# A change to a kernel

A Trainium2 kernel in Tile for eight cores. Each change is traced through the code before it is run; then its result is given, and at the end why.

## The inputs

From the reference program:

~~~python
kernel_name = 'mk_perceiver_d1_seqx_r2_40a6de'
~~~

The reference program's inputs, by name, type and shape, before any split over the cores:

~~~text
x: bfloat16 [4, 128, 512]
ctx_1024: bfloat16 [4, 2048, 512]
L0_xattn_Wq: bfloat16 [512, 512]
L0_xattn_bq: bfloat16 [512]
L0_xattn_Wk: bfloat16 [512, 512]
L0_xattn_bk: bfloat16 [512]
L0_xattn_Wv: bfloat16 [512, 512]
L0_xattn_bv: bfloat16 [512]
L0_xattn_Wo: bfloat16 [512, 512]
L0_xattn_bo: bfloat16 [512]
L0_attn_Wq: bfloat16 [512, 512]
L0_attn_Wk: bfloat16 [512, 512]
L0_attn_Wv: bfloat16 [512, 512]
L0_attn_Eq: bfloat16 [129, 32]
L0_attn_Ek: bfloat16 [129, 32]
L0_attn_Ev: bfloat16 [129, 32]
L0_ffn_Wq: bfloat16 [512, 512]
L0_ffn_bq: bfloat16 [512]
L0_ffn_Wk: bfloat16 [512, 512]
L0_ffn_bk: bfloat16 [512]
L0_ffn_Wv: bfloat16 [512, 512]
L0_ffn_bv: bfloat16 [512]
L0_ffn_Wp: bfloat16 [512, 512]
L0_ffn_bp: bfloat16 [512]
L0_ffn_Wr: bfloat16 [15, 512]
L0_ffn_br: bfloat16 [15]
L0_ffn_Ws: bfloat16 [2, 512]
L0_ffn_bs: bfloat16 [2]
L0_ffn_temperature: bfloat16 [16, 1, 1]
L0_ffn_query_embedding: bfloat16 [16, 1, 32]
~~~

## The kernel

This version passes the check below. Parts that the changes do not touch are left out, as marked.

~~~python
import math
import concourse.bass as bass
import concourse.tile as tile
from concourse import mybir
from concourse.kernels.custom_comms.mesh import tile_mesh_allgather_device
BF = mybir.dt.bfloat16
F32 = mybir.dt.float32
ALU = mybir.AluOpType
ACT = mybir.ActivationFunctionType
AX = mybir.AxisListType
GROUPS = [list(range(8))]
BAD_BELOW = 32768.0
SC = 1.0 / math.sqrt(32.0)
def input_shard_spec():
    return {
        "x": (("core_a", "core_b"), None, None),
        "ctx_1024": (None, ("core_a", "core_b", "hbm"), None),
        "L0_attn_Wq": (None, "hbm"),
        "L0_attn_Wk": (None, "hbm"),
        "L0_attn_Wv": (None, "hbm"),
    }
def kernel(tc, ins, outs):
    nc = tc.nc
    PE, DVE, SA, PO, SP = nc.tensor, nc.vector, nc.scalar, nc.gpsimd, nc.sync
# ... lines 25 to 29 left out
    def alltoall(cc, sem, dst, src):
        cc.remote_dma_broadcast_einops(dst[:], src[:].rearrange("p b h g q -> p (b h) (g q)"), remote_sem=sem,
                                       rearrange="R p S f -> S p R f")
        cc.wait_inc(sem, 16, acquire=[dst[:]])
    with tc.sbuf_pool(name="const", bufs=1) as cp, \
# ... lines 35 to 38 left out
        class Late:
            after = None
            def dma_start(self, **kw):
                d = nc.sync.dma_start(**kw)
                tc.add_manual_dep(d.ins, self.after, mybir.DependencyInfo(mybir.DependencyClass.Sync,
                                                                          mybir.DependencyReason.SCHED_ONLY))
                return d
        LT = Late()
        def load_w(name, cols=512, eng=SP):
            t = cp.tile([128, 4, cols], BF, name=name + "_sb")
            eng.dma_start(out=t[:], in_=ins[name].rearrange("(c p) n -> p c n", p=128))
            return t
        def load_bc(name, n, parts=128, eng=SP):
            t = cp.tile([parts, n], BF, name=name + "_bc")
            eng.dma_start(out=t[:], in_=ins[name].rearrange("(o n) -> o n", o=1).to_broadcast([parts, n]))
            return t
        def load_pp(name, eng=SP):
            t = cp.tile([128, 4], BF, name=name + "_pp")
            with nc.allow_non_contiguous_dma(reason="bias"):
                eng.dma_start(out=t[:], in_=ins[name].rearrange("(c p) -> p c", p=128))
            return t
        xb_sb = cp.tile([128, 512], BF, name="xb_sb")
        SP.dma_start(out=xb_sb[:], in_=xf_d)
        nc.scalar.preload_act_table_set("natural_log_exp_and_others")
        ctx_sb = s1.tile([128, 8, 512], BF, name="ctx_sb")
# ... lines 64 to 66 left out
        wk_x = cp.tile([128, 4, 512], BF, name="wk_x")
# ... lines 68 to 74 left out
        bk_x = cp.tile([128, 4], F32, name="bk_xf")
        zer = cp.tile([128, 512], BF, name="zer")
        DVE.memset(zer[:], 0.0)
        repl = cp.tile([128, 4, 4, 32], BF, name="repl")
        qb = cp.tile([128, 4, 2, 32, 4], BF, name="qb")
        kb = cp.tile([128, 4, 2, 32, 4], BF, name="kb")
        onb = cp.tile([128, 4], BF, name="onb")
        v2 = cp.tile([128, 8, 33], BF, name="v2")
        v3 = cp.tile([128, 16, 33], BF, name="v3")
        idh = cp.tile([128, 64], BF, name="idh")
        blk = cp.tile([128, 128], BF, name="blk")
        qz = cp.tile([128, 4, 2, 128], BF, name="qz")
        epst = cp.tile([128, 1], F32, name="epst")
        PO.memset(epst[:], 1e-5)
        ident = cp.tile([128, 128], BF, name="ident")
# ... lines 90 to 93 left out
        selk = cp.tile([128, 256], BF, name="selk")
        selk1 = cp.tile([1, 256], BF, name="selk1")
        selq = cp.tile([128, 256], BF, name="selq")
        selq1 = cp.tile([1, 256], BF, name="selq1")
# ... lines 98 to 121 left out
        ev_d = nc.dram_tensor("ev_ext", [256, 32], BF)
        evt = cp.tile([128, 128, 32], BF, name="evt")
        ones1 = cp.tile([1, 128], BF, name="ones1")
        PO.memset(ones1[:], 1.0)
        def layernorm(dst, src, n, eng=DVE):
            st = dp.tile([128, 6], F32, name="ln_st")
            mv = dp.tile([128, 2], F32, name="ln_mv")
            rs = dp.tile([128, 1], F32, name="ln_rs")
            DVE.bn_stats(out=st[:n], in_=src)
            DVE.bn_aggr(out=mv[:n], in_=st[:n])
            SA.activation(out=rs[:n], in_=mv[:n, 1:2], func=ACT.Ln, bias=epst[:n])
            SA.activation(out=rs[:n], in_=rs[:n], func=ACT.Exp, scale=-0.5)
            DVE.tensor_scalar(out=dst, in0=src, scalar1=mv[:n, 0:1], scalar2=rs[:n], op0=ALU.subtract, op1=ALU.mult)
        def inv_std(mv):
            rs = dp.tile([128, 1], F32, name="ln_rs")
            dg = dp.tile([128, 128], BF, name="ln_dg")
            SA.activation(out=rs[:], in_=mv[:, 1:2], func=ACT.Ln, bias=epst[:])
            SA.activation(out=rs[:], in_=rs[:], func=ACT.Exp, scale=-0.5)
            SA.activation(out=dg[:], in_=ident[:], func=ACT.Copy, scale=rs[:])
            return dg
        def transpose_scaled(pool, names, xc, dg, dst):
            pts = [pool.tile([128, 2, 128], F32, name=n) for n in names]
            for c in range(4):
                PE.matmul(pts[c // 2][:, c % 2, :], lhsT=xc[:, c * 128:(c + 1) * 128], rhs=dg[:], start=c % 2 == 0,
                          stop=True, skip_group_check=True)
            DVE.tensor_copy(out=dst[:, 0:2, :], in_=pts[0][:])
            SA.copy(out=dst[:, 2:4, :], in_=pts[1][:])
        osb = [cp.tile([128, 4, 2, 4, 64], BF, name="osb%d" % k) for k in range(2)]
        orx = [cp.tile([128, 8, 256], BF, name="orx%d" % k) for k in range(2)]
        evn = [0]
        def evac(out, in_):
            evn[0] += 1
            if evn[0] % 2:
                SA.copy(out=out, in_=in_)
            else:
                DVE.tensor_copy(out=out, in_=in_)
        with tc.psum_pool(name="ps1", bufs=3) as pp, tc.psum_pool(name="ps1s", bufs=2) as sp_, \
                tc.psum_pool(name="ps1d", bufs=1) as dpp:
            wm = pp.tile([128, 512], F32, name="pa")
            for j in range(8):
                PE.matmul(wm[:], lhsT=zer[:, 0:128], rhs=zer[:], start=True, stop=True)
            ctxT = s1.tile([128, 4, 8, 128], BF, name="ctxT")
            def ctx_transpose(t):
                if t in (2, 3):
                    pt = sp_.tile([128, 16, 128], BF, name="s")[:, 0:4]
                else:
                    pt = pp.tile([128, 4, 128], BF, name="pa")
                for c in range(4):
                    PE.transpose(out=pt[:, c, :], in_=ctx_sb[:, t, c * 128:(c + 1) * 128], identity=ident[:])
                (SA.copy if t in (0, 2, 5, 7) else DVE.tensor_copy)(out=ctxT[:, :, t, :], in_=pt[:, :, :])
            xn = s1.tile([128, 512], BF, name="xn")
            layernorm(xn[:], xb_sb[:], 128)
            for t in range(4):
                ctx_transpose(t)
            xnT = s1.tile([128, 4, 64], BF, name="xnT")
            pt = pp.tile([128, 4, 64], F32, name="pa")
            for c in range(4):
                PE.matmul(pt[:, c, :], lhsT=xn[:, c * 128:(c + 1) * 128], rhs=idh[:], start=c == 0, stop=True,
                          skip_group_check=True)
            DVE.tensor_copy(out=xnT[:], in_=pt[:])
            SA.copy(out=bk_x[:], in_=bk_xb[:])
            kT = s1.tile([128, 4, 8, 128], BF, name="kT")
            def kproj(kc, m):
                ps = pp.tile([128, 512], F32, name="pa")
                for c in range(4):
                    PE.matmul(ps[:], lhsT=wk_x[:, c, m * 128:(m + 1) * 128],
                              rhs=ctxT[:, c, kc * 4:(kc + 1) * 4, :], start=c == 0, stop=c == 3)
                dst = kT[:, m, kc * 4:(kc + 1) * 4, :].rearrange("p b k -> p (b k)")
                if (m == 0 and kc == 0) or m % 2 and (kc or m == 1):
                    SA.activation(out=dst, in_=ps[:], func=ACT.Identity, bias=bk_x[:, m:m + 1], scale=1.0)
                else:
                    DVE.tensor_scalar(out=dst, in0=ps[:], scalar1=bk_x[:, m:m + 1], scalar2=None, op0=ALU.add)
            kproj(0, 0)
            ps = pp.tile([128, 4, 64], F32, name="pa")
# ... lines 196 to 200 left out
            qT = s1.tile([128, 4, 64], BF, name="qT")
            qdone = DVE.tensor_add(out=qT[:], in0=ps[:], in1=bq_x[:].unsqueeze(2).to_broadcast([128, 4, 64]))
            qall = cp.tile([128, 8, 256], BF, name="qall")
# ... lines 204 to 206 left out
            ekq = cp.tile([128, 64], BF, name="ekq")
            ekq1 = cp.tile([1, 64], BF, name="ekq1")
# ... lines 209 to 214 left out
            ev = cp.tile([128, 32], BF, name="ev")
            ev1 = cp.tile([1, 32], BF, name="ev1")
# ... lines 217 to 225 left out
            bk_fb = cp.tile([128, 4], BF, name="bk_fb")
            qe = cp.tile([128, 4], BF, name="qe")
            temp = cp.tile([128, 4], BF, name="temp")
# ... lines 229 to 236 left out
            brs = cp.tile([1, 17], BF, name="brs")
            LT.dma_start(out=brs[:, 0:15], in_=ins["L0_ffn_br"].rearrange("(o n) -> o n", o=1))
            LT.dma_start(out=brs[:, 15:17], in_=ins["L0_ffn_bs"].rearrange("(o n) -> o n", o=1))
            wrs = cp.tile([17, 512], BF, name="wrs")
            LT.dma_start(out=wrs[0:15, :], in_=ins["L0_ffn_Wr"][:, :])
            LT.dma_start(out=wrs[15:17, :], in_=ins["L0_ffn_Ws"][:, :])
            v = s1.tile([128, 8, 512], BF, name="v")
            def vproj(t):
                ps = pp.tile([128, 512], F32, name="pa")
                for c in range(4):
                    PE.matmul(ps[:], lhsT=ctxT[:, c, t, :], rhs=wv_x[:, c, :], start=c == 0, stop=c == 3)
                DVE.tensor_add(out=v[:, t, :], in0=ps[:], in1=bv_x[:])
            Eall = s1.tile([128, 4 * 4096 + 512], BF, name="Eall")
            E = [Eall[:, u * 4096:(u + 1) * 4096].rearrange("p (t i m b q) -> p t i m b q", t=4, i=2, m=2, b=4)
# ... lines 251 to 253 left out
            def scores(i):
# ... lines 255 to 257 left out
                s = sp_.tile([128, 2, 2, 4, 64], F32, name="s")
# ... lines 259 to 261 left out
                if i < 14:
                    eh = dp.tile([128, 512], BF, name="eh%d" % (i % 2))
# ... lines 264 to 266 left out
            def quarter(i):
                if i >= 14:
                    eh = dp.tile([128, 512], BF, name="eh%d" % (i % 2))
                    DVE.tensor_add(out=eh[:], in0=et[i][:, 0:512], in1=et[i][:, 512:1024])
                    et[i] = eh
                eg = dp.tile([128, 256], BF, name="eg")
                DVE.tensor_add(out=eg[:], in0=et[i][:, 0:256], in1=et[i][:, 256:512])
                et[i] = eg
            def density(i):
                u, t = divmod(i, 4)
                n = 4
                if t == 0:
                    dens[u] = dpp.tile([128, 64], F32, name="den_ps")
                for j in range(n):
                    PE.matmul(dens[u][:], lhsT=ident[:], rhs=et[i][:, j * 64:(j + 1) * 64],
                              start=(t == 0 and j == 0), stop=(t == 3 and j == n - 1))
                if t == 3 and u < 3:
                    norm(u)
            ones_need = cp.tile([1, 1], F32, name="ones_need")
            PO.memset(ones_need[:], BAD_BELOW)
            onesc = cp.tile([128, 1], F32, name="onesc")
            PO.memset(onesc[:], 1.0)
            okf = cp.tile([128, 4, 64], F32, name="okf")
            def score_mm(s, u, t):
                qh, kc = divmod(u, 2)
                mp, ip = divmod(t, 2)
                for mm in range(2):
                    m = mp * 2 + mm
                    for b in range(4):
                        for j in range(2):
                            r = 32 * (ip * 2 + j)
                            PE.matmul(s[:, j, mm, b, :], lhsT=kT[r:r + 32, m, kc * 4 + b, :],
                                      rhs=qall[r:r + 32, b * 2 + qh, m * 64:(m + 1) * 64],
                                      start=(mm == 0 and b == 0), stop=True, skip_group_check=True)
            def flags(u, rb):
                f = okf[:, u, :]
                if u == 3:
                    DVE.tensor_scalar(out=f, in0=rb[:, 0, :], scalar1=1e-30, scalar2=None, op0=ALU.is_ge)
                    DVE.scalar_tensor_tensor(out=f, in0=rb[:, 0, :], scalar=1e25, in1=f, op0=ALU.is_le, op1=ALU.mult)
                    return
                lo = dp.tile([128, 64], F32, name="flo")
                PO.tensor_scalar(out=lo[:], in0=rb[:, 0, :], scalar1=1e-30, scalar2=None, op0=ALU.is_ge)
                PO.tensor_scalar(out=f, in0=rb[:, 0, :], scalar1=1e25, scalar2=None, op0=ALU.is_le)
                PO.tensor_mul(out=f, in0=f, in1=lo[:])
            def verdict():
                fc = pp.tile([1, 256], F32, name="pa")
                PE.matmul(fc[:], lhsT=onesc[:], rhs=okf[:].rearrange("p k q -> p (k q)"), start=True, stop=True)
                return fc
            def decide(fc):
                cnt = cp.tile([1, 1], F32, name="cnt")
                bad = cp.tile([1, 1], mybir.dt.int32, name="bad")
                junk = cp.tile([1, 256], F32, name="junk")
                SA.activation(out=junk[:], in_=fc[:], func=ACT.Identity, accum_out=cnt[:])
                SA.activation(out=bad[:], in_=cnt[:], func=ACT.Relu, scale=-1.0, bias=ones_need[0:1, :])
                return bad
            def guard(bad):
                reg = nc.values_load(bad[0:1, 0:1], min_val=0, max_val=2 ** 31 - 1)
                with tc.If(reg != 0, preferred_fallthrough_block=False):
                    safe()
            sf = s1.tile([128, 4, 64], F32, name="sf")
            qm = s1.tile([128, 4, 64], BF, name="qm")
            mxs = s1.tile([128, 4, 64], F32, name="mxs")
            dsm = s1.tile([128, 4, 64], F32, name="dsm")
            red = s1.tile([128, 64], F32, name="red")
            def safe():
                kTf = kT[:].rearrange("p m t k -> p (m t k)")
                qf = qall[:].rearrange("p r f -> p (r f)")
                vf = v[:].rearrange("p t n -> p (t n)")
                of = osb[0][:].rearrange("p b h g q -> p (b h g q)")
                pf = [pos[bp][:].rearrange("p b m q -> p (b m q)") for bp in range(2)]
                mf = mxs[:].rearrange("p k q -> p (k q)")
                df = dsm[:].rearrange("p k q -> p (k q)")
                def heads(off):
                    return Eall[:, bass.ds(off, 2048)].rearrange("p (i y) -> p i y", i=4)[:, :, 0:64]
                def four(n):
                    qh, kc, m, b = n // 32, (n // 16) % 2, (n // 4) % 4, n % 4
                    for i in range(4):
                        r = slice(32 * i, 32 * i + 32)
                        DVE.tensor_copy(out=qm[r, i, :], in_=qf[r, bass.ds(b * 512 + m * 64 + qh * 256, 64)])
                    PE.matmul(s[:].rearrange("p i q -> p (i q)"),
                              lhsT=kTf[:, bass.ds(m * 1024 + kc * 512 + b * 128, 128)],
                              rhs=qm[:].rearrange("p i q -> p (i q)"), start=True, stop=True)
                s = pp.tile([128, 4, 64], F32, name="pa")
                DVE.memset(mxs[:], -3e38)
                DVE.memset(dsm[:], 0.0)
                DVE.memset(qm[:], 0.0)
                with tc.For_i(0, 64) as n:
                    mx = mf[:, bass.ds((n // 16) * 64, 64)]
                    four(n)
                    DVE.tensor_reduce(out=red[:], in_=s[:].rearrange("p i q -> p q i"), axis=AX.X, op=ALU.max)
                    DVE.tensor_max(out=mx, in0=mx, in1=red[:])
                with tc.For_i(0, 64) as n:
                    mx = mf[:, bass.ds((n // 16) * 64, 64)]
                    dn = df[:, bass.ds((n // 16) * 64, 64)]
                    off = (n // 16) * 4096 + ((n // 8) % 2) * 2048 + ((n // 4) % 2) * 256 + (n % 4) * 64
                    four(n)
                    DVE.tensor_sub(out=sf[:], in0=s[:], in1=mx.unsqueeze(1).to_broadcast([128, 4, 64]))
                    SA.activation(out=sf[:], in_=sf[:], func=ACT.Exp, scale=SC)
                    DVE.tensor_copy(out=heads(off), in_=sf[:])
                    DVE.tensor_reduce(out=red[:], in_=sf[:].rearrange("p i q -> p q i"), axis=AX.X, op=ALU.add)
                    DVE.tensor_add(out=dn, in0=dn, in1=red[:])
                DVE.reciprocal(out=dsm[:], in_=dsm[:])
                for u in range(4):
                    e = Eall[:, u * 4096:(u + 1) * 4096].rearrange("p (n q) -> p n q", q=64)
                    DVE.tensor_mul(out=e, in0=e, in1=dsm[:, u:u + 1, :].to_broadcast([128, 64, 64]))
                with tc.For_i(0, 16) as n:
                    m, b = n // 4, n % 4
                    po = s
                    for kc in range(2):
                        PE.matmul(po[:], lhsT=vf[:, bass.ds(b * 512 + m * 128 + kc * 2048, 128)],
                                  rhs=heads((m // 2) * 2048 + (m % 2) * 256 + b * 64 + kc * 4096),
                                  start=kc == 0, stop=kc == 1)
                    for i in range(4):
                        r = slice(32 * i, 32 * i + 32)
                        SA.copy(out=of[r, bass.ds(b * 512 + m * 64, 64)], in_=po[r, i, :])
                DVE.tensor_copy(out=osb[0][:, :, 1], in_=osb[0][:, :, 0])
                with tc.For_i(0, 8) as n:
                    m, b = n // 2, n % 2
                    for bp in range(2):
                        PE.matmul(s[:], lhsT=vf[:, bass.ds(b * 512 + m * 128 + bp * 1024, 128)],
                                  rhs=heads((m // 2) * 2048 + (m % 2) * 256 + b * 64 + bp * 128 + 8192),
                                  start=True, stop=True)
                        for i in range(4):
                            r = slice(32 * i, 32 * i + 32)
                            SA.copy(out=pf[bp][r, bass.ds(b * 256 + m * 64, 64)], in_=s[r, i, :])
            def norm(u):
                rb = dp.tile([128, 1, 64], BF, name="rb%d" % (u % 2))
                with nc.allow_low_precision(reason="attention weights are bf16"):
                    DVE.reciprocal(out=rb[:, 0, :], in_=dens[u][:])
                flags(u, rb)
                for t in range(4):
                    muls.append((E[u][:, t].rearrange("p i m b q -> p (i m b) q"), rb))
            muls = []
            def mul(n, eng=DVE, at=0):
                for _ in range(n):
                    e, rb = muls.pop(at)
                    eng.tensor_mul(out=e, in0=e, in1=rb[:].to_broadcast([128, 16, 64]))
            pos = {}
            def pv(qh, g, kcs):
                if kcs[0] == 0:
                    pos[g] = pp.tile([128, 2, 4, 64], F32, name="pa")
                po = pos[g]
                for kc in kcs:
                    for o in range(2):
                        for n in range(4):
                            b, m = (g * 2 + o, n) if qh else (n, g * 2 + o)
                            for i in range(4):
                                h = m * 4 + i
                                PE.matmul(po[32 * i:32 * i + 32, o, n, :],
                                          lhsT=v[:, kc * 4 + b, h * 32:h * 32 + 32],
                                          rhs=E[qh * 2 + kc][:, m // 2 * 2 + i // 2, i % 2, m % 2, b, :],
                                          start=(kc == 0 and o == 0 and n == 0), stop=True, skip_group_check=True)
                if kcs[-1] and not qh:
                    SA.copy(out=osb[0][:, :, 0, g * 2:g * 2 + 2].rearrange("p b m q -> p m b q"), in_=po[:])
            def pv_out(bp):
                dst = osb[1][:, bp * 2:bp * 2 + 2, 0]
                (DVE.tensor_copy if bp else SA.copy)(out=dst, in_=pos[bp][:])
            def twin(qh, bp):
                src, dst = (osb[qh][:, bp * 2:bp * 2 + 2, h] for h in range(2))
                (DVE.tensor_copy if qh and bp else SA.copy)(out=dst, in_=src)
            wfT = {n: cp.tile([128, 4, 512], BF, name="wfT_" + n) for n in "qkvp"}
            wrsT = cp.tile([128, 4, 17], BF, name="wrsT")
            def wprep(n, c, act=None, pool=None, name="pa"):
                pt = pool.tile([128, 512] if name != "s" else [128, 2048], BF, name=name)[:, 0:512]
                for o in range(4):
                    PE.transpose(out=pt[:, o * 128:(o + 1) * 128], in_=wf[n][:, o, c * 128:(c + 1) * 128],
                                 identity=ident[:])
                if act == "later":
                    return lambda: SA.copy(out=wfT[n][:, c, :], in_=pt)
                if act:
                    SA.copy(out=wfT[n][:, c, :], in_=pt)
                elif act is False:
                    DVE.tensor_copy(out=wfT[n][:, c, :], in_=pt)
                else:
                    evac(wfT[n][:, c, :], pt)
            csc = cp.tile([128, 4], F32, name="csc")
            bk_f = cp.tile([128, 4], F32, name="bk_f")
            def softplus():
                sp0 = cp.tile([128, 4], F32, name="sp0")
                sp1 = cp.tile([128, 4], F32, name="sp1")
                SA.activation(out=sp0[:], in_=temp[:], func=ACT.Abs)
                SA.activation(out=sp1[:], in_=sp0[:], func=ACT.Exp, scale=-1.0)
                SA.activation(out=sp0[:], in_=sp1[:], func=ACT.Ln, bias=1.0)
                DVE.scalar_tensor_tensor(out=sp1[:], in0=temp[:], scalar=0.0, in1=sp0[:], op0=ALU.max, op1=ALU.add)
                DVE.tensor_scalar(out=csc[:], in0=sp1[:], scalar1=SC, scalar2=None, op0=ALU.mult)
                DVE.tensor_mul(out=bk_f[:], in0=bk_fb[:], in1=csc[:])
            def wrprep(pp):
                pt = pp.tile([128, 4, 32], BF, name="p_c")
                for c in range(4):
                    PE.transpose(out=pt[:, c, 0:17], in_=wrs[:, c * 128:(c + 1) * 128], identity=ident[0:17, 0:17])
                SA.copy(out=wrsT[:], in_=pt[:, :, 0:17])
            tabs = cp.tile([128, 3, 256], BF, name="tabs")
            tab0 = cp.tile([32, 3, 256], BF, name="tab0")
            eqr = cp.tile([32, 256], BF, name="eqr")
            tab_d = nc.dram_tensor("tab_d", [3, 32, 256], BF)
            post = cp.tile([128, 128], BF, name="post")
            def tables(pp):
                both = pp.tile([128, 2, 512], F32, name="s")
                pe_, pq_ = both[0:64, 0, 0:256], both[0:32, 1, 0:256]
                PE.matmul(pe_, lhsT=ekq[:], rhs=selk[:], start=True, stop=False)
                PE.matmul(pe_, lhsT=ekq1[:], rhs=selk1[:], start=False, stop=True)
                PE.matmul(pq_, lhsT=ekq[:, 32:64], rhs=selq[:], start=True, stop=False)
                PE.matmul(pq_, lhsT=ekq1[:, 32:64], rhs=selq1[:], start=False, stop=True)
                SA.copy(out=tab0[:, 0, :], in_=both[0:32, 0, 0:256])
                SA.copy(out=eqr[:], in_=both[32:64, 0, 0:256])
                SA.copy(out=tab0[:, 1, :], in_=pq_)
                DVE.tensor_mul(out=tab0[:, 2, :], in0=eqr[:], in1=tab0[:, 0, :])
                SP.dma_start(out=tab_d.rearrange("t d y -> d t y"), in_=tab0[:])
                for a in range(4):
                    SP.dma_start(out=tabs[32 * a:32 * a + 32, :, 3:256],
                                 in_=bass.AP(tab_d[:, :, :].tensor, a, [[256, 32], [8192, 3], [1, 253]]))
            def value_table(pp):
                pv_ = pp.tile([128, 2, 32], F32, name="p_l1")
                for j in range(2):
                    PE.matmul(pv_[:, j, :], lhsT=selk[:, j * 128:(j + 1) * 128], rhs=ev[:], start=j == 0, stop=False,
                              skip_group_check=True)
                    PE.matmul(pv_[:, j, :], lhsT=selk1[:, j * 128:(j + 1) * 128], rhs=ev1[:], start=False, stop=True,
                              skip_group_check=True)
                def out():
                    evx = cp.tile([128, 2, 32], BF, name="evx")
                    SA.copy(out=evx[:], in_=pv_[:])
                    SP.dma_start(out=ev_d.rearrange("(j p) d -> p j d", p=128), in_=evx[:])
                    SP.dma_start(out=evt[:].rearrange("p l d -> p (l d)"),
                                 in_=bass.AP(ev_d[:, :].tensor, 0, [[32, 128], [1, 4096]]))
                return out
            for m in range(1, 4):
                kproj(0, m)
            with tc.collective(replica_groups=GROUPS, shared_outs=[o[:] for o in orx], sems=2) as cc:
                fill = {0: [lambda t=t: ctx_transpose(t) for t in range(4, 8)],
                        1: [lambda: kproj(1, 0), lambda: kproj(1, 1)], 2: [lambda: kproj(1, 2), lambda: kproj(1, 3)]}
                for t in range(4):
                    fill[3 + t] = [lambda t=t: vproj(2 * t), lambda t=t: vproj(2 * t + 1)]
                fill[7] = [lambda: pv(0, 0, (0, 1)), lambda: pv(0, 1, (0, 1))]
                for p in range(8):
                    scores(2 * p)
                    scores(2 * p + 1)
                    if p < 7 and p > 0:
                        quarter(2 * p - 2)
                        quarter(2 * p - 1)
                    for j, f in enumerate(fill[p]):
                        if p >= 3 and p < 7 and j == 0:
                            mul(1)
                        f()
                        if p < 7 and p > 0 and j == 0:
                            density(2 * p - 2)
                            density(2 * p - 1)
                    if p >= 3 and p < 7:
                        mul(1)
                mul(1, PO, 1)
                for i in range(12, 15):
                    quarter(i)
                quarter(15)
                mul(1)
                for i in range(12, 16):
                    density(i)
                norm(3)
                mul(1, PO, 2)
                wprep("q", 0, True, pp, "pa")
                twin(0, 0)
                twin(0, 1)
                wm = sp_.tile([128, 2, 512], F32, name="s")
                for j in range(3):
                    PE.matmul(wm[:, 0], lhsT=zer[:, 0:128], rhs=zer[:], start=True, stop=True)
                fc = verdict()
                mul(2)
                bad = decide(fc)
                pv(1, 0, (0,))
                pv(1, 1, (0,))
                mul(3)
                wprep("q", 1, True, sp_, "s")
                wprep("q", 2, True, sp_, "s")
                guard(bad)
                alltoall(cc, cc.sems[0], orx[0], osb[0])
                wm = pp.tile([128, 512], F32, name="pa")
                PE.matmul(wm[:], lhsT=zer[:, 0:128], rhs=zer[:], start=True, stop=True)
                pv(1, 0, (1,))
                pv(1, 1, (1,))
                pv_out(0)
                pv_out(1)
                twin(1, 0)
                twin(1, 1)
                tables(sp_)
                for j in range(4):
                    PE.matmul(wm[:], lhsT=zer[:, 0:128], rhs=zer[:], start=True, stop=True)
                alltoall(cc, cc.sems[1], orx[1], osb[1])
        s1_cm.__exit__(None, None, None)
        wp_cm = tc.sbuf_pool(name="work", bufs=1)
        wp = wp_cm.__enter__()
        x1 = wp.tile([128, 512], F32, name="x1")
        aout = wp.tile([128, 256], BF, name="aout")
        with tc.psum_pool(name="ps2", bufs=1) as pp:
            x1p = pp.tile([128, 512], F32, name="p_c")
            PE.matmul(x1p[:], lhsT=ident[:], rhs=xb_sb[:], start=True, stop=False)
            PE.matmul(x1p[:], lhsT=ones1[:], rhs=bo_x[0:1, :], start=False, stop=False)
            oT = wp.tile([128, 4, 128], BF, name="oT")
            osum = [pp.tile([128, 4, 64], F32, name=n) for n in ("p_a", "p_b")]
            def add_heads(qh):
                for r in range(8):
                    PE.matmul(osum[qh][:].rearrange("p g q -> p (g q)"), lhsT=ident[:], rhs=orx[qh][:, r, :],
                              start=r == 0, stop=r == 7)
                DVE.tensor_copy(out=oT[:, :, qh * 64:(qh + 1) * 64], in_=osum[qh][:])
            softplus()
            add_heads(0)
            add_heads(1)
            wprep("k", 0, True, pp, "p_l1")
            wprep("k", 1, True, pp, "p_r0")
            for c in range(4):
                PE.matmul(x1p[:], lhsT=oT[:, c, :], rhs=wo_x[:, c, :], start=False, stop=c == 3)
            x1c = wp.tile([128, 512], BF, name="x1c")
            st = wp.tile([128, 6], F32, name="st1")
            mv = wp.tile([128, 2], F32, name="mv1")
            DVE.bn_stats(out=st[:], in_=x1p[:])
            DVE.bn_aggr(out=mv[:], in_=st[:])
            wprep("k", 2, True, pp, "p_r1")
            dg = inv_std(mv)
            DVE.tensor_scalar(out=x1c[:], in0=x1p[:], scalar1=mv[:, 0:1], scalar2=None, op0=ALU.subtract)
            k3 = wprep("k", 3, "later", pp, "p_r0")
            vt = value_table(pp)
            wm = pp.tile([128, 512], F32, name="p_r1")
            for j in range(3):
                PE.matmul(wm[:], lhsT=zer[:, 0:128], rhs=zer[:], start=True, stop=True)
            x1T = wp.tile([128, 4, 128], BF, name="x1T")
            transpose_scaled(pp, ("p_a", "p_l0"), x1c, dg, x1T)
            vt()
            k3()
            for j in range(2):
                PE.matmul(wm[:], lhsT=zer[:, 0:128], rhs=zer[:], start=True, stop=True)
            qn = wp.tile([128, 2, 128], BF, name="qn")
            kn = wp.tile([128, 2, 128], BF, name="kn")
            for (w, dst, nm) in ((wq_a, qn, "p_b"), (wk_a, kn, "p_w")):
                ps = pp.tile([128, 2, 128], F32, name=nm)
                for m in range(2):
                    for c in range(4):
                        PE.matmul(ps[:, m, :], lhsT=w[:, c, m * 128:(m + 1) * 128], rhs=x1T[:, c, :],
                                  start=(m == 0 and c == 0), stop=c == 3, skip_group_check=True)
                if dst is qn:
                    DVE.tensor_copy(out=dst[:], in_=ps[:])
                else:
                    SA.copy(out=dst[:], in_=ps[:])
            for i in range(4):
                r = slice(32 * i, 32 * i + 32)
                PO.tensor_copy(out=qz[r, i], in_=qn[r])
            for (src, dst, nm) in ((qn, qb, "p_r"), (kn, kb, "p_l")):
                ps = [pp.tile([128, 2, 2, 128], F32, name=nm + "%d" % j) for j in range(2)]
                for i in range(4):
                    PE.matmul(ps[i // 2][:, i % 2].rearrange("p m l -> p (m l)"), lhsT=repl[:, i].rearrange("p g d -> p (g d)"),
                              rhs=src[:].rearrange("p m l -> p (m l)"), start=i % 2 == 0, stop=True, skip_group_check=True)
                for g in range(4):
                    r = slice(32 * g, 32 * g + 32)
                    for j in range(2):
                        o = dst[r, 3 - g, j].rearrange("p n h -> p h n")
                        i_ = ps[j][r].rearrange("p i m (n g) -> p (i m) n g", g=4)[:, :, :, 3 - g]
                        (SA.copy if j else DVE.tensor_copy)(out=o, in_=i_)
            pp_ = pp.tile([128, 128], F32, name="p_a")
            for n in range(32):
                PE.matmul(pp_[:, 4 * n:4 * n + 4], lhsT=tabs[:, 2, 127 - 4 * n:255 - 4 * n], rhs=onb[:], start=n == 0,
                          stop=True, skip_group_check=True)
            DVE.tensor_copy(out=post[:], in_=pp_[:])
            lg = [pp.tile([128, 128, 4], F32, name=n) for n in ("p_b", "p_w")]
            for k in range(2):
                for h in range(4):
                    PE.matmul(lg[k][:, :, h], lhsT=qz[:, (4 * k + h) // 2, h % 2, :], rhs=kn[:, h % 2, :],
                              start=h == 0, stop=False, skip_group_check=True)
            rk_ps = [pp.tile([128, 64, 8], F32, name="p_r%d" % j) for j in range(2)]
            for n in range(32):
                l = 4 * (n % 16)
                PE.matmul(rk_ps[n // 16][:, l:l + 4, :], lhsT=tabs[:, 0, 127 - 4 * n:255 - 4 * n], rhs=qb[:, :, :, n, :],
                          start=n % 16 == 0, stop=True, skip_group_check=True)
            for k in range(2):
                PE.matmul(lg[k][:], lhsT=post[:], rhs=ident[:].unsqueeze(2).to_broadcast([128, 128, 4]),
                          start=False, stop=False, skip_group_check=True)
            rk = [wp.tile([128, 8, 64], BF, name="rk%d" % j) for j in range(2)]
            for j in range(2):
                (SA.copy if j else DVE.tensor_copy)(out=rk[j][:], in_=rk_ps[j][:].rearrange("m l h -> m h l"))
            SA.copy(out=x1[:], in_=x1p[:])
            nmx = [wp.tile([128, 4], F32, name="nmx%d" % k) for k in range(2)]
            P2 = wp.tile([128, 8, 128], BF, name="P2")
            PT = wp.tile([128, 8, 128], BF, name="PT")
            for k in range(2):
                for n in range(32):
                    PE.matmul(lg[k][:, 4 * n:4 * n + 4, :], lhsT=tabs[:, 1, 127 - 4 * n:255 - 4 * n], rhs=kb[:, :, k, n, :],
                              start=False, stop=False, skip_group_check=True)
                for h in range(4):
                    for j in range(2):
                        PE.matmul(lg[k][64 * j:64 * j + 64, :, h], lhsT=rk[j][:, 4 * k + h, :], rhs=ident[:],
                                  start=False, stop=True, skip_group_check=True)
                DVE.tensor_reduce(out=nmx[k][:], in_=lg[k][:].rearrange("l m h -> l h m"), axis=AX.X, op=ALU.max)
                DVE.tensor_scalar(out=nmx[k][:], in0=nmx[k][:], scalar1=-SC, scalar2=None, op0=ALU.mult)
            vps = pp.tile([128, 256], F32, name="p_a")
            for c in range(4):
                PE.matmul(vps[:], lhsT=x1T[:, c, :], rhs=wv_a[:, c, :], start=c == 0, stop=c == 3)
            DVE.tensor_copy(out=v2[:, :, 0:32], in_=vps[:].rearrange("p (h d) -> p h d", h=8))
            for c, nm in ((2, "p_r0"), (3, "p_r1")):
                wprep("v", c, False, pp, nm)
            ptp = [pp.tile([128, 4, 128], BF, name=n) for n in ("p_l0", "p_l1")]
            for k in range(2):
                for h in range(4):
                    SA.activation(out=P2[:, 4 * k + h, :], in_=lg[k][:, :, h], func=ACT.Exp,
                                  bias=nmx[k][:, h:h + 1], scale=SC)
                    PE.transpose(out=ptp[k][:, h, :], in_=P2[:, 4 * k + h, :], identity=ident[:])
                DVE.tensor_copy(out=PT[:, 4 * k:4 * k + 4, :], in_=ptp[k][:])
            rv_ps = [pp.tile([128, 16, 4, 8], F32, name="p_r%d" % j) for j in range(2)]
            for n in range(32):
                PE.matmul(rv_ps[n // 16][:, n % 16].rearrange("p g h -> p h g"),
                          lhsT=evt[:, 124 - 4 * n:128 - 4 * n, :].rearrange("m l d -> m (l d)"),
                          rhs=PT[:, :, 4 * n:4 * n + 4], start=n % 16 == 0, stop=True, skip_group_check=True)
            av = pp.tile([128, 8, 33], F32, name="p_a")
            for i in range(4):
                for m in range(2):
                    PE.matmul(av[:, m * 4 + i, :], lhsT=PT[:, i * 2 + m, :], rhs=v2[:, m * 4 + i, :],
                              start=(i == 0 and m == 0), stop=False, skip_group_check=True)
            wm = pp.tile([128, 512], F32, name="p_b")
            for j in range(3):
                PE.matmul(wm[:], lhsT=zer[:, 0:128], rhs=zer[:], start=True, stop=True)
            rv = [wp.tile([32, 8, 16, 4], BF, name="rv%d" % j) for j in range(2)]
            for j in range(2):
                for g in range(4):
                    o = rv[j][:, :, :, g]
                    i_ = rv_ps[j][96 - 32 * g:128 - 32 * g, :, g, :].rearrange("d n h -> d h n")
                    if j:
                        SA.copy(out=o, in_=i_)
                    else:
                        DVE.tensor_copy(out=o, in_=i_)
            for i in range(4):
                for m in range(2):
                    for j in range(2):
                        PE.matmul(av[64 * j:64 * j + 64, m * 4 + i, 0:32],
                                  lhsT=rv[j][:, i * 2 + m].rearrange("d n g -> d (n g)"), rhs=ident[0:32, 0:32],
                                  start=False, stop=True, skip_group_check=True)
            for j in range(4):
                PE.matmul(wm[:], lhsT=zer[:, 0:128], rhs=zer[:], start=True, stop=True)
            rss = wp.tile([128, 8], F32, name="rss")
            DVE.reciprocal(out=rss[:], in_=av[:, :, 32])
            DVE.tensor_mul(out=aout[:].rearrange("p (h d) -> p h d", h=8), in0=av[:, :, 0:32],
                           in1=rss[:].unsqueeze(2).to_broadcast([128, 8, 32]))
        aall = wp.tile([128, 8, 256], BF, name="aall")
        tile_mesh_allgather_device(tc, aall[:], aout[:], "R p f -> S p R f", replica_groups=GROUPS)
        x2 = wp.tile([128, 512], F32, name="x2")
        x2b = wp.tile([128, 512], BF, name="x2b")
        fin = wp.tile([128, 256], BF, name="fin")
        off = half * 64
        with tc.psum_pool(name="ps3", bufs=1) as pp:
            st2 = wp.tile([128, 2, 6], F32, name="st2")
# ... lines 710 to 712 left out
            for k, (n, c) in enumerate((("q", 3), ("v", 0), ("v", 1), ("p", 0), ("p", 1), ("p", 2), ("p", 3))):
                wprep(n, c, k % 2 == 0, pp, ("p_s0", "p_s1", "p_s2", "p_s3", "p_b", "p_a", "p_d")[k])
            wrprep(pp)
            wm = pp.tile([128, 512], F32, name="p_c")
            for j in range(6):
                PE.matmul(wm[:], lhsT=zer[:, 0:128], rhs=zer[:], start=True, stop=True)
            DVE.tensor_add(out=x2[:, oth], in0=aall[:, bass.ds(bidx * 2 + 1 - half, 1), :].rearrange("p r f -> p (r f)"),
                           in1=x1[:, oth])
            DVE.bn_stats(out=st2[:, 1, :], in_=x2[:, oth])
            mv = wp.tile([128, 2], F32, name="mv3")
            DVE.bn_aggr(out=mv[:], in_=st2[:])
            dg = inv_std(mv)
            x2c = wp.tile([128, 512], BF, name="x2c")
            DVE.tensor_scalar(out=x2c[:], in0=x2[:], scalar1=mv[:, 0:1], scalar2=None, op0=ALU.subtract)
            PO.tensor_copy(out=x2b[:], in_=x2[:])
            x2T = wp.tile([128, 4, 128], BF, name="x2T")
            transpose_scaled(pp, ("p_a", "p_d"), x2c, dg, x2T)
            qp = pp.tile([128, 4, 64], F32, name="p_b")
# ... lines 731 to 737 left out
            sq = wp.tile([128, 256], BF, name="sq")
            SA.activation(out=sq[:], in_=qp[:].rearrange("p m l -> p (m l)"), func=ACT.Square)
            kp = [pp.tile([128, 2, 128], F32, name=n) for n in ("p_c", "p_s0")]
            ssq = pp.tile([128, 256], F32, name="p_a")
# ... lines 742 to 747 left out
            nrm = wp.tile([128, 256], F32, name="nrm")
            SA.activation(out=nrm[:], in_=ssq[:], func=ACT.Ln)
            SA.activation(out=nrm[:], in_=nrm[:], func=ACT.Exp, scale=-0.5)
            k3T = wp.tile([128, 4, 128], BF, name="k3T")
# ... lines 752 to 757 left out
            q3 = wp.tile([128, 4, 64], F32, name="q3")
            DVE.tensor_mul(out=q3[:].rearrange("p m l -> p (m l)"), in0=qp[:].rearrange("p m l -> p (m l)"), in1=nrm[:])
            q3T = wp.tile([128, 4, 64], BF, name="q3T")
            DVE.tensor_add(out=q3T[:], in0=q3[:], in1=qe[:].unsqueeze(2).to_broadcast([128, 4, 64]))
            vp = pp.tile([128, 512], F32, name="p_d")
# ... lines 763 to 765 left out
            sc3 = [pp.tile([128, 2, 128], F32, name="p_s%d" % i) for i in range(4)]
# ... lines 767 to 773 left out
            xo = pp.tile([128, 256], F32, name="p_a")
# ... lines 775 to 780 left out
            nm3 = wp.tile([128, 4, 2], F32, name="nm3")
            P3 = wp.tile([128, 4, 2, 128], BF, name="P3")
            ptp = [pp.tile([128, 4, 128], BF, name=n) for n in ("p_b", "p_c")]
# ... lines 784 to 790 left out
            PT3 = wp.tile([128, 8, 128], BF, name="PT3")
            DVE.tensor_copy(out=PT3[:, 0:4, :], in_=ptp[0][:])
            xres = wp.tile([128, 256], F32, name="xres")
            DVE.tensor_copy(out=xres[:], in_=xo[:])
            DVE.tensor_copy(out=PT3[:, 4:8, :], in_=ptp[1][:])
            av = pp.tile([128, 8, 33], F32, name="p_a")
# ... lines 797 to 802 left out
            rs3 = wp.tile([128, 8], F32, name="rs3")
            DVE.reciprocal(out=rs3[:], in_=av[:, :, 32])
            hn = wp.tile([128, 2, 128], BF, name="hn")
            DVE.tensor_mul(out=hn[:].rearrange("p j (i d) -> p (j i) d", i=4), in0=av[:, :, 0:32],
                           in1=rs3[:].unsqueeze(2).to_broadcast([128, 8, 32]))
            pt = pp.tile([128, 2, 128], BF, name="p_s0")
            for j in range(2):
                PE.transpose(out=pt[:, j, :], in_=hn[:, j, :], identity=ident[:])
            hT = wp.tile([128, 2, 128], BF, name="hT")
            DVE.tensor_copy(out=hT[:], in_=pt[:])
            gp = pp.tile([128, 17], F32, name="p_s1")
            op = pp.tile([128, 256], F32, name="p_s2")
# ... lines 815 to 827 left out
            gm = wp.tile([128, 2], F32, name="gm")
            gs = wp.tile([128, 2], F32, name="gs")
            ge = wp.tile([128, 17], F32, name="ge")
# ... lines 831 to 835 left out
            t8 = wp.tile([128, 8], F32, name="t8")
            DVE.max(out=t8[:], in_=ge[:, 0:15])
            DVE.tensor_reduce(out=gs[:, 1:2], in_=ge[:, 15:17], axis=AX.X, op=ALU.add)
            gr = wp.tile([128, 2], F32, name="gr")
            DVE.reciprocal(out=gr[:], in_=gs[:])
            t3 = wp.tile([128, 1], F32, name="t3")
            DVE.tensor_reduce(out=t3[:], in_=t8[:, 0:3], axis=AX.X, op=ALU.add)
            sw = wp.tile([128, 2], F32, name="sw")
            DVE.tensor_scalar(out=sw[:], in0=ge[:, 15:17], scalar1=gr[:, 1:2], scalar2=math.sqrt(2.0), op0=ALU.mult,
                              op1=ALU.mult)
            rt = wp.tile([128, 1], F32, name="rt")
            DVE.scalar_tensor_tensor(out=rt[:], in0=t3[:], scalar=gr[:, 0:1], in1=sw[:, 1:2], op0=ALU.mult, op1=ALU.mult)
            DVE.tensor_scalar(out=rt[:], in0=rt[:], scalar1=6.0 / math.sqrt(2.0), scalar2=None, op0=ALU.mult)
            g_ = wp.tile([128, 1], F32, name="g_")
            DVE.scalar_tensor_tensor(out=g_[:], in0=sw[:, 0:1], scalar=sw[:, 0:1], in1=rt[:], op0=ALU.mult, op1=ALU.add)
            DVE.scalar_tensor_tensor(out=fin[:], in0=op[:], scalar=g_[:], in1=xres[:], op0=ALU.mult, op1=ALU.add)
        fall = wp.tile([128, 8, 256], BF, name="fall")
# ... lines 853 to 855 left out
        SA.dma_start(out=ov[:, :, 256:512], in_=fall[64:128])
        wp_cm.__exit__(None, None, None)
~~~

## The check

Each version is built for the chip and then run in the instruction-level simulator with its race detector on. The run must end, and the outputs must be finite and agree with the reference within bounds. A version can fail by a data race, a semaphore race, a deadlock, NaN or inf, wrong values, a read of memory that it has not written, or a refusal by the build. The simulator fills memory that was never written with NaN and refuses most reads of bytes that still belong to an earlier tile. Tile gives a tile its slot at its first write; tiles of one tag take their slots in the order in which the code first writes them, while other ready work may be reordered; a deadlock over slots is found when the kernel is built.

## Change 1, to the kernel above

~~~diff
--- before.py
+++ after.py
@@ -535,9 +535,11 @@
                 mul(3)
                 wprep("q", 1, True, sp_, "s")
                 wprep("q", 2, True, sp_, "s")
+                wm = pp.tile([128, 512], F32, name="pa")
+                for j in range(2):
+                    PE.matmul(wm[:], lhsT=zer[:, 0:128], rhs=zer[:], start=True, stop=True)
                 guard(bad)
                 alltoall(cc, cc.sems[0], orx[0], osb[0])
-                wm = pp.tile([128, 512], F32, name="pa")
                 PE.matmul(wm[:], lhsT=zer[:, 0:128], rhs=zer[:], start=True, stop=True)
                 pv(1, 0, (1,))
                 pv(1, 1, (1,))
~~~

### Trace

1. Hunks, in order.
   - Added before `guard(bad)`: a `wm` tile `[128, 512]` F32 from `pp`, tag `pa` (pool `ps1`, `bufs=3`), and two matmuls of `zer` into it.
   - Removed after `alltoall(cc, cc.sems[0], orx[0], osb[0])`: the old `wm = pp.tile(... name="pa")`. The following `PE.matmul(wm[:], ...)` stays, as do the four after `tables(sp_)`. All now write the tile first written before the guard.
   - No semaphore, shape or index changes. The first-write order on tag `pa` changes.

2. Are the new operands legal? The output is 512 fp32, one 2 KiB PSUM bank, which is the Trainium skill's limit for one matmul output. `lhsT=zer[:, 0:128]` and `rhs=zer[:]` are bf16 in SBUF, written by `DVE.memset(zer[:], 0.0)` long before. Each matmul has `start=True, stop=True`, and nothing reads `wm`. Values and legality are closed by those lines.

3. Could the new `start=True` matmuls clear another group's accumulation bits? The skill says `first_mm` clears bits over the whole bank of the output. `wm` fills one bank and PSUM tiles are padded to a bank, so `pos[0]` and `pos[1]` lie in other banks. `pv(1, g, (1,))` therefore still adds onto its kc = 0 sums, provided the slots are distinct. This suspicion closes.

4. Slots of `pa`, in first-write order near the end of the collective block.
   - `wprep("q", 0, True, pp, "pa")`: written by PE, evacuated at once by `SA.copy`; releasable.
   - `fc = verdict()`: written by PE, last read by `SA.activation(out=junk[:], in_=fc[:], ...)` in `decide`; releasable before the guard.
   - `pos[0]`, from `pv(1, 0, (0,))`: written again by `pv(1, 0, (1,))` and read by `pv_out(0)`, both after the guard.
   - `pos[1]`, from `pv(1, 1, (0,))`: likewise live until `pv_out(1)`.
   - The earlier `pos` tiles of `pv(0, ...)` end with the copy into `osb[0]`, so they are releasable.
   With `bufs=3`, the two `pos` tiles hold two slots across the guard and one slot remains.

5. Who uses the third slot before the change? `safe()` is traced inside `tc.If` and contains `s = pp.tile([128, 4, 64], F32, name="pa")`. Its first write is the matmul in `four(n)`. With `pos[0]` and `pos[1]` held, `s` takes the slot left by `fc`. After the If, `s` is released and the old `wm` takes that slot. The count is 3 of 3, which fits.

6. After the change: the first-write order becomes `pos[0]`, `pos[1]`, `wm`, `s`. `wm` takes the third slot before the guard. Is it free again when `s` needs it? Its accesses continue with the single `PE.matmul(wm[:], ...)` after `alltoall` and with four more after `tables(sp_)`. A release depends on all accessors, so `wm` stays live past the If.

7. Can `s` obtain any other slot? `pos[0]` and `pos[1]` are written inside the If itself: `SA.copy(out=pf[bp][r, ...], in_=s[r, i, :])`, where `pf` views `pos[bp]`. They are read afterwards by `pv_out`. So neither can be released before the If is finished. Four tiles are live at once on three slots: `pos[0]`, `pos[1]`, `wm`, `s`.

8. Does the runtime condition avoid this? `tc.If(reg != 0, ...)` may never be taken on good data, but its body is still traced and scheduled, and its tiles are allocated at build. The untaken branch does not help.

9. Could the later `wm` matmuls be moved ahead of the If, freeing the slot? They need only `zer` and `wm`, so data alone does not pin them. However, they follow the branch in program order, the kernel's `tc.manual_schedule` lists PE, and the If is scheduled as a discrete unit with its own control flow. Moving them would mean hoisting instructions over a branch, against the order written for PE. This is the only escape, and it looks unlikely.

10. Remaining places. `alltoall` on `orx[0]` and `osb[0]` is unchanged, as are its semaphore waits. `tables(sp_)` uses tag `s` of another pool, untouched by `pa`. The two extra matmuls sit on PE between the transposes of `wprep("q", 2, ...)` and the guard, and share no bank with them. None of these adds a fault.

11. Forecast: the first fault is the slot cycle on `pa`. `s` inside the If waits for a release of `wm`, `pos[0]` or `pos[1]`, and each of those has accesses after the If, which cannot end without `s`. It should be found as a deadlock while the kernel is built, before any value is computed.

Verdict before the run: it deadlocks (chance of passing: 6 in 100).

### Result

The version deadlocked.

~~~text
concourse.bass_interp.DeadlockException: Deadlock detected!
Tile pa_1174 (needed by I-1173, BassTileConditionalBlock from kernel.py::324) is waiting for a slot of tag 'pa' (without tag= or offset=, a tile's tag is its name) of pool 'ps1' (bufs=3); all of that tag's slots are held by pa_1075, pa_1108, pa_1156.
If the tiles on a line above must be live at the same time, raise bufs= for their tag or give some of them another tag.
Core 0, ins I-1265, InstRemoteDMABroadcastHostgenTriggerAnt from kernel.py::31 deadlocked waiting for instruction I-1240, InstTensorCopy from kernel.py::381 to complete in instruction I-1265
Core 0, ins I-1265, InstRemoteDMABroadcastHostgenTriggerAnt from kernel.py::31 deadlocked waiting for instruction I-1241, InstTensorCopy from kernel.py::381 to complete in instruction I-1265
Core 0, ins I-1265, InstRemoteDMABroadcastHostgenTriggerAnt from kernel.py::31 deadlocked waiting for instruction I-1242, InstTensorCopy from kernel.py::382 to complete in instruction I-1265
Core 0, ins I-1266, InstRemoteWaitInc from kernel.py::33 deadlocked waiting for instruction I-1265, InstRemoteDMABroadcastHostgenTriggerAnt from kernel.py::31 to complete in instruction I-1266
Core 0, ins I-1267, InstMatmult from kernel.py::543 deadlocked waiting for instruction I-1173, BassTileConditionalBlock from kernel.py::324 to start in instruction I-1267
Core 0, ins I-1268, InstMatmult from kernel.py::415 deadlocked waiting for instruction I-1258, InstTensorCopy from kernel.py::391 to complete in instruction I-1268
Core 0, ins I-1268, InstMatmult from kernel.py::415 deadlocked waiting for instruction I-1223, InstTensorTensor from kernels/tile_own_4c95e1
~~~

## Trying a fix

Steps 6 and 7 found it: `pa_1174` is `s` inside the If (I-1173), and the three holders are `pos[0]` (`pa_1075`), `pos[1]` (`pa_1108`) and `wm` (`pa_1156`). Only `wm` needs no life across the guard, so the later matmuls need their own tile again.

~~~diff
--- before.py
+++ after.py
@@ -541,4 +541,5 @@
                 guard(bad)
                 alltoall(cc, cc.sems[0], orx[0], osb[0])
+                wm = pp.tile([128, 512], F32, name="pa")
                 PE.matmul(wm[:], lhsT=zer[:, 0:128], rhs=zer[:], start=True, stop=True)
                 pv(1, 0, (1,))
~~~

The early `wm` now ends with its two matmuls before `guard(bad)`, so `s` can take its slot and the later `wm` follows `s`. At most 3 tiles of `pa` are live at once, against `bufs=3`. The early tile can reuse the slot of `fc`, whose last reader is in `decide`. Each of the added matmuls starts afresh in a bank nobody reads, so no value changes. A second hidden fault looks unlikely. Chance of passing: 95 in 100.

The patched version passed the check.

The run confirms that ending the early `wm` before the guard cures the fault for the check; it ran nothing on a chip. Both added matmuls stay. Given up is the sharing of one `wm` tile across the guard: the removed allocation line is back. In the forecast, "a bank nobody reads" is false: nothing reads the tile `wm`, but its slot also serves `fc` before it and `s` after it, which are read at other times.

## Why change 1 failed

The deciding rule comes from the build's message and the way Tile releases tiles: a tile first written inside an arm needs a free slot of its tag when the conditional block is scheduled, and a tile gives its slot back only after its last access. Before the change, `wm` was first written after the If, so `s` had the third `pa` slot and returned it first.

On a chip. The build stops while the instructions are being ordered, so no program exists and nothing reaches a chip.

The trace in hindsight. The forecast was right, and steps 6 and 7 decided it. Step 9 left one doubt open, that the later matmuls might be hoisted over the branch. The message settles it: the matmul at `kernel.py::543` waits for the conditional block to start, so it was not moved ahead.

To carry over. When a tile's first write moves ahead of a conditional while its last use stays behind it, count the tiles of its tag live across the conditional, plus those first written inside its arms, against `bufs`, even if the arm rarely runs.
